# A change to a kernel

A Trainium2 kernel in raw Bass. Each change is traced through the code before it is run; then its result is given, and at the end why.

## The inputs

From the reference program:

~~~python
kernel_name = 'mk_gps_d1_gnn_r16_032e58'
~~~

The reference program's inputs, by name, type and shape:

~~~text
x: float32 [3125, 256]
src: int32 [103125]
dst: int32 [103125]
edge_type_8: int32 [103125]
L0_gnn_weights: float32 [3, 8, 256, 256]
L0_gnn_roots: float32 [3, 256, 256]
L0_gnn_biases: float32 [3, 256]
L0_mix_W_qkv: float32 [256, 384]
L0_mix_W_out: float32 [128, 256]
L0_mix_b_out: float32 [256]
L0_ffn_Wr: float32 [256, 8]
L0_ffn_br: float32 [8]
L0_ffn_ln_g: float32 [8, 256]
L0_ffn_ln_b: float32 [8, 256]
L0_ffn_W1: float32 [8, 256, 1024]
L0_ffn_b1: float32 [8, 1024]
L0_ffn_W2: float32 [8, 1024, 256]
L0_ffn_b2: float32 [8, 256]
~~~

## The kernel

This version passes the check below. Parts that the changes do not touch are left out, as marked.

~~~python
import concourse.bass as bass
from concourse import mybir
from contextlib import ExitStack
F32 = mybir.dt.float32
I32 = mybir.dt.int32
U32 = mybir.dt.uint32
ALU = mybir.AluOpType
ACT = mybir.ActivationFunctionType
AXX = mybir.AxisListType.X
P = 128
N_NODES, D = 3125, 256
KD = D // P
NT = -(-N_NODES // P)
# ... lines 14 to 17 left out
REL, LAYERS = 8, 3
# ... lines 19 to 22 left out
REAL_TILES = -(-EDGES // P)
SPAN = 34
SPANS = -(-REAL_TILES // SPAN)
STEP = SPAN // 2
HALVES = (range(0, STEP // 2), range(STEP // 2, STEP))
STEPS = 2 * SPANS
ETILES = REAL_TILES
LAST_TILES = ETILES - (STEPS - 1) * STEP
assert 0 < LAST_TILES <= len(HALVES[0])
TURNS = 2 * STEPS - 1
# ... lines 33 to 47 stand in the diff
FULL_R = (EDGES - FULL_C * P * P) // P
REST = EDGES - FULL_C * P * P - FULL_R * P
# ... lines 50 to 53 left out
EXP, HF = 8, 1024
HC = HF // P
TOK = TG * P
TOPK = 2
# ... lines 58 to 64 stand in the diff
def gps_layer(nc, x, src, dst, etype, gw, groots, gbias, wqkv, wout, bout,
              Wr, br, ln_g, ln_b, W1, b1, W2, b2, out):
    ctx = ExitStack()
    with ctx:
        ctx.enter_context(nc.allow_non_contiguous_dma(reason="short bias and window columns"))
        def sb(name, shape, dt=F32):
            return ctx.enter_context(nc.sbuf_tensor(name, shape, dt))
        y_dram = [nc.dram_tensor(f"y_dram{i}", (NP * REL, D), F32).ap() for i in range(2)]
        xs_dram = nc.dram_tensor("xs_dram", (XS_T * P, D), F32).ap()
        ys_dram = nc.dram_tensor("ys_dram", (XS_T * P, D), F32).ap()
        b1_dram = nc.dram_tensor("b1_dram", (EXP, HF), F32).ap()
        win_dram = nc.dram_tensor("win_dram", (EC * P,), I32).ap()
        xtok = sb("xtok", [P, NT, D])
        hT_all = sb("hT_all", [P, NP, KD])
        ident = sb("ident", [P, P])
        ones = sb("ones", [P, P])
        zcol = sb("zcol", [P, 1])
# ... lines 82 to 87 left out
        zrow = sb("zrow", [P, D])
# ... lines 89 to 95 left out
        def carve(n):
            a = arena[:, used[0]:used[0] + n]
            used[0] += n
            assert used[0] <= ARENA, used[0]
            return a
# ... lines 101 to 109 left out
        idx_ring = carve(STEP).bitcast(I32)
        wrel = carve(KD * REL * D).rearrange("p (k n) -> p k n", k=KD)
        wroot = carve(KD * D).rearrange("p (k n) -> p k n", k=KD)
        ybuf = carve(4 * 512).rearrange("p (c n) -> p c n", c=4)
        stage = carve(TG * KD * P).rearrange("p (c k n) -> p c k n", c=TG, k=KD)
        xnt = carve(TG * D).rearrange("p (c n) -> p c n", c=TG)
        wqkv_sb = carve(KD * 3 * HID).rearrange("p (k n) -> p k n", k=KD)
        wout_sb = carve(D)
        bout_sb = carve(D)
        mark = used[0]
        e_src = carve(EC * P).bitcast(I32).rearrange("p (c n) -> p c n", c=EC)
        e_dst = carve(EC * P).bitcast(I32).rearrange("p (c n) -> p c n", c=EC)
        e_typ = carve(EC * P).bitcast(I32).rearrange("p (c n) -> p c n", c=EC)
        e_dstf = carve(EC * P).rearrange("p (c n) -> p c n", c=EC)
        e_idx = carve(EC * P).rearrange("p (c n) -> p c n", c=EC)
        e_loc = carve(EC * P).rearrange("p (c n) -> p c n", c=EC)
        e_in = carve(EC * P).rearrange("p (c n) -> p c n", c=EC)
        e_win = carve(EC)
        e_wini = carve(EC).bitcast(I32)
        e_viol = carve(2)
# ... lines 130 to 135 stand in the diff
        vtok = carve(NP).rearrange("p (t n) -> p t n", t=NT)
        ktok = carve(2 * P).rearrange("p (c n) -> p c n", c=2)
# ... lines 138 to 141 left out
        mctx = carve(D)
        used[0] = 0
        w2a = carve(EXP * HC * D).rearrange("p (q e n) -> p q (e n)", e=EXP, q=HC)
# ... lines 145 to 153 stand in the diff
        pr = carve(NT * EXP).rearrange("p (t e) -> p t e", t=NT)
        hit = [carve(NT * EXP).rearrange("p (t e) -> p t e", t=NT) for _ in range(TOPK)]
# ... lines 156 to 166 left out
        slot_exp = carve(XS_T).bitcast(I32)
        slot_expf = carve(XS_T)
        spos = carve(NT)
        ytok = carve(TG * D).rearrange("p (c n) -> p c n", c=TG)
        yT = carve(TG * KD * P).rearrange("p (c k n) -> p c k n", c=TG, k=KD)
        used[0] -= TG * KD * P
        before = carve(NT * EXP).rearrange("p (t e) -> p t e", t=NT)
        tile_cnt = carve(EXP * NT).rearrange("p (e t) -> p e t", t=NT)
        upto = carve(EXP * NT).rearrange("p (e t) -> p e t", t=NT)
        past = carve(XS_T * EXP).rearrange("p (s e) -> p s e", s=XS_T)
        sgT, turned_y, yrow = yT[:, 0, :, :], yT[:, 1, :, :], ytok[:, 0, :]
        hflat = hT_all[:, :, :].rearrange("p n k -> p (n k)")
        hrow = hflat[:, 0:HF]
        hTq = hflat[:, HF:2 * HF].rearrange("p (q n) -> p q n", q=HC)
        b1t = [hflat[:, (2 + i) * HF:(3 + i) * HF] for i in range(2)]
        b2t = [hflat[:, 4 * HF + i * D:4 * HF + (i + 1) * D] for i in range(2)]
# ... lines 183 to 185 left out
        back = [w2a[:, q, 0:TG * D].rearrange("p (j d) -> p j d", j=TG) for q in range(4)]
        bank = [ctx.enter_context(nc.psum_tensor(f"bank{i}", [P, 512], F32)) for i in range(8)]
        names = """x_in edge_in gb_in wrel_in mixw_in ffw_in win_out win_in out_st
            const pads edges_made edge_turned edge_back viol_sum flag_set node_ready
            var_made sd_made xn_made xn_turned stage_full
            y_mm y_act y_dve node_mm root_out qkv_out
# ... lines 192 to 198 stand in the diff
        s_gath = [ctx.enter_context(nc.semaphore(f"gath{j}")) for j in range(STEP)]
        s_yst = [ctx.enter_context(nc.semaphore(f"y_stored{c}")) for c in range(4)]
        s_wexp = [ctx.enter_context(nc.semaphore(f"w{c}_in")) for c in (1, 2)]
        s_xs = [ctx.enter_context(nc.semaphore(f"xs_in{c}")) for c in range(2)]
# ... lines 203 to 206 left out
        def wait(eng, s, v):
            if isinstance(v, int) and v <= 0:
                return
            eng.wait_ge(S[s] if isinstance(s, str) else s, v)
        def wait_apart(eng, s, v):
            wait(eng, s, v)
            eng.nop(nofuse=True)
        def steps(eng, n, body):
            body(0)
            with eng.Fori(1, n) as i:
                body(i)
        def edge_loop(span, eng):
            span(0, ())
            span(1, ())
            span(2, ((0, ALONE),))
# ... lines 222 to 230 stand in the diff
            return (i + (STEPS - (j >= LAST_TILES)) * l + 1) * 16
        def features(t):
# ... lines 233 to 240 left out
        def _(sp):
# ... lines 242 to 246 left out
                    sp.dma_start(wrel[:, k, :].rearrange("p (r n) -> p r n", r=REL), w_rel[l][:, k]).then_inc(S["wrel_in"], 16)
                sp.dma_start(wroot, w_root[l]).then_inc(S["wrel_in"], 16)
# ... lines 249 to 255 stand in the diff
                sp.dma_start(e[:, 0:FULL_C, :], a[0:at0].rearrange("(c p l) -> p c l", p=P, l=P)).then_inc(S["edge_in"], 16)
                sp.dma_start(e[0:FULL_R, FULL_C, :], a[at0:at1].rearrange("(p l) -> p l", l=P)).then_inc(S["edge_in"], 16)
# ... lines 258 to 263 left out
            for a, b in ((gcols, ln_g.rearrange("e (k p) -> p e k", p=P)), (bcols, ln_b.rearrange("e (k p) -> p e k", p=P))):
                for e in range(EXP):
# ... lines 266 to 272 stand in the diff
            sp.dma_start(win_row[0:1, :], win_dram.rearrange("(o n) -> o n", o=1)).then_inc(S["win_in"], 16)
            for l in range(LAYERS):
                yd = y_dram[l % 2].rearrange("(t p r) d -> p t (r d)", p=P, r=REL)
                def store(t):
                    for c in range(4):
                        wait(sp, "y_act" if c % 2 == 0 else "y_dve", 2 * NT * l + 2 * t + c // 2 + 1)
# ... lines 279 to 286 left out
            sp.wait_ge(S["mix_add"], NT)
            sp.wait_ge(S["node_mm"], NT * LAYERS)
# ... lines 289 to 296 stand in the diff
                             W2.rearrange("e (q p) n -> q p e n", p=P)[q]).then_inc(s_wexp[1], 16)
            sp.wait_ge(S["b1_st"], 16)
            sp.wait_ge(S["slots_made"], 2)
            sp.wait_ge(S["scat_st"], 16 * TOPK * NT)
            def load_rows(s, c):
                sp.dma_start(xs[c], xs_dram.rearrange("(t p) d -> p t d", p=P)[:, bass.ds(s, 1), :].rearrange("p o d -> p (o d)")).then_inc(s_xs[c], 16)
            def load_bias(s, c):
                e = sp.value_load(slot_exp[0:1, bass.ds(s, 1)], min_val=0, max_val=EXP - 1)
                sp.dma_start(b1t[c], b1_dram[bass.ds(e, 1), :].to_broadcast([P, HF])).then_inc(s_bias[c], 16)
                sp.dma_start(b2t[c], b2[bass.ds(e, 1), :].to_broadcast([P, D])).then_inc(s_bias[c], 16)
# ... lines 307 to 319 stand in the diff
            feed(0)
            with sp.Fori(1, SLOT_T // 2) as i:
# ... lines 322 to 328 stand in the diff
                if g < NG - 1:
                    sp.dma_start(out[g * TOK:(g + 1) * TOK, :].rearrange("(t p) d -> p t d", p=P), xtok[:, g * TG:(g + 1) * TG, :]).then_inc(S["out_st"], 16)
# ... lines 331 to 335 left out
        def _(pool):
# ... lines 337 to 343 left out
            nc.gpsimd.memset(zrow[:, :], 0.0).then_inc(S["const"], 1)
# ... lines 345 to 347 left out
            nc.gpsimd.iota(e_span, [[P, EC]], base=0, channel_multiplier=1).then_inc(S["const"], 1)
            nc.gpsimd.memset(ident[:, :], 0.0).then_inc(S["const"], 1)
# ... lines 350 to 368 left out
            pool.wait_ge(S["zero_st"], 32)
            pool.wait_ge(S["slots_made"], 1)
# ... lines 371 to 374 left out
            for c in range(2):
                pool.wait_ge(s_ys[c], 16 * (SLOT_T // 2))
            for g in range(NG):
                for c in range(TOPK):
                    b = (2 * g + c) % 4
                    if g >= 2:
                        pool.wait_ge(S["combined"], TOPK * TG * (g - 1))
# ... lines 382 to 385 left out
        def _(act):
# ... lines 387 to 392 left out
            def ring(l, i, h):
                half = HALVES[h]
                first = isinstance(i, int) and i == 0
                wait(act, "tile_mm", ETILES * l if first else ETILES * l + STEP * i + half[-1] + 1 - STEP)
                nc.scalar.copy(idx_ring[:, half[0]:half[-1] + 1],
                               idx_i[:, bass.ds(STEP * i + half[0], len(half))]).then_inc(S["ix_ready"], 1)
            def y_even(l, t, c):
                wait(act, "y_mm", 4 * NT * l + 4 * t + c + 1)
                wait(act, s_yst[c], 16 * (NT * l + t))
                nc.scalar.copy(ybuf[:, c, :], bank[c][:, :]).then_inc(S["y_act"], 1)
# ... lines 403 to 407 left out
            def relu(l, t):
                act.wait_ge(S["node_ready"], NT * (l - 1) + t + 1)
# ... lines 410 to 416 left out
            def first_nodes(i):
                for j in range(TG):
# ... lines 419 to 421 left out
                    nc.scalar.copy(stage[:, j, :, :], bank[6 + j % 2][:, 0:D].rearrange("p (k n) -> p k n", k=KD)).then_inc(S["stage_full"], 1)
# ... lines 423 to 430 left out
            def sigmoid(t):
                act.wait_ge(S["node_ready"], NT * (LAYERS - 1) + t + 1)
# ... lines 433 to 438 left out
            def y_back(t):
                wait(act, "y_turned", t + 1)
                wait(act, "router_mm", t)
                nc.scalar.copy(turned_y, bank[2][:, 0:D].rearrange("p (k n) -> p k n", k=KD)).then_inc(S["y_out"], 1)
# ... lines 443 to 447 left out
            def scale_w1(e):
                act.wait_ge(S["b1_mm"], 1)
                nc.scalar.activation(w1a[:, 1, e * HF:(e + 1) * HF], w1a[:, 1, e * HF:(e + 1) * HF], ACT.Copy,
                                     scale=gcols[:, e, 1:2]).then_inc(S["w_scaled"], 1)
# ... lines 452 to 457 left out
            for l in range(LAYERS):
                outside = act.value_load(flag[0:1, 0:1], min_val=0, max_val=1)
                final = l == LAYERS - 1
                with act.If(outside < 1):
# ... lines 462 to 468 stand in the diff
                                ring(l, 2 * m + 1, 0)
                            if u == HALVES[1][-1] and not is_last(m):
                                ring(l, 2 * m + 1, 1)
                            if final and is_last(m) and u in SCALE_AT:
                                scale_w1(SCALE_AT[u])
                            for t, at in nodes:
                                if final:
                                    if at.get(u + 2) == 0:
                                        sigmoid(t)
                                    if at.get(u) in (1, 2):
                                        deviation(t, at[u] - 1)
                                    if at.get(u) == 3:
                                        y_back(t)
                                else:
                                    if at.get(u + 2) == 0:
                                        relu(l + 1, t)
                                    if at.get(u) in (0, 2):
                                        y_even(l + 1, t, at[u])
                                    if at.get(u) == 4:
                                        root_back(l + 1, t)
                    edge_loop(span, act)
# ... lines 490 to 505 left out
            act.wait_ge(S["router_in"], 1)
            nc.scalar.activation(pr, lg, ACT.Exp).then_inc(S["router_exp"], 1)
            def rows_back(n, c):
                act.wait_ge(S["xs_turned"], n + 1)
                nc.scalar.copy(xsT[c], bank[0][:, 0:D].rearrange("p (k n) -> p k n", k=KD)).then_inc(S["xs_back"], 1)
# ... lines 511 to 516 left out
            def slot(i):
                for c in range(2):
                    s = 2 * i + c
                    act.wait_ge(S["hid_turned"], 2 * s + 2)
                    nc.scalar.copy(hTq[:, HC // 2:HC, :], bank[4][:, :].rearrange("p (q n) -> p q n", q=HC // 2)).then_inc(S["hid_back_s"], 1)
# ... lines 522 to 528 left out
        def _(dve):
            chain = [0]
            def link(ins):
                chain[0] += 1
                ins.then_inc(S["chain_v"], 1)
                dve.wait_ge(S["chain_v"], chain[0])
            def fence():
                link(nc.vector.memset(zcol[:, :], 0.0))
            def row_stats(rows):
# ... lines 538 to 543 left out
                nc.vector.tensor_scalar(mv[:, :, 1], mv[:, :, 1], EPS, None, ALU.add).then_inc(S["var_made"], 1)
            dve.wait_ge(S["const"], 9)
            link(nc.vector.tensor_scalar(node_in[:, :], pad_pos[:, 0, :], float(N_NODES), None, ALU.is_lt))
            link(nc.vector.tensor_scalar(rstd2[:, :], node_in[:, :], -1.0, 1.0, ALU.mult, ALU.add))
            link(nc.vector.tensor_scalar(pad_pos[:, 1, :], pad_pos[:, 0, :], float(SLOTS + P - (NT - 1) * P), None, ALU.add))
            link(nc.vector.tensor_scalar(pad_pos[:, 0, :], pad_pos[:, 0, :], float(SLOTS - (NT - 1) * P), None, ALU.add))
            link(nc.vector.tensor_tensor(pad_pos[:, :, :], pad_pos[:, :, :], rstd2[:, :].unsqueeze(1).to_broadcast([P, TOPK, NT]), ALU.mult))
# ... lines 551 to 554 left out
            nc.vector.scalar_tensor_tensor(out=e_idx, in0=e_src, scalar=float(REL), in1=e_typ, op0=ALU.mult, op1=ALU.add)
            link(nc.vector.tensor_reduce(out=e_win, in_=e_dstf, op=ALU.min, axis=AXX))
            link(nc.vector.tensor_scalar(e_win, e_win, float(NP - WIN), None, ALU.min))
            nc.vector.tensor_copy(e_wini, e_win).then_inc(S["edges_made"], 1)
            link(nc.vector.tensor_tensor(e_loc, e_dstf, e_win.unsqueeze(2).to_broadcast([P, EC, P]), ALU.subtract))
            nc.vector.memset(zcol[:, :], 0.0).then_inc(S["edges_made"], 1)
            link(nc.vector.tensor_scalar(e_in, e_dstf, NO_NODE / 2, None, ALU.is_lt))
# ... lines 562 to 573 stand in the diff
            link(nc.vector.tensor_reduce(out=e_viol[:, 1:2], in_=e_late, op=ALU.add, axis=AXX))
            nc.vector.tensor_tensor(e_viol[:, 0:1], e_viol[:, 0:1], e_viol[:, 1:2], ALU.add).then_inc(S["edges_made"], 1)
# ... lines 576 to 579 left out
            def y_odd(l, t, c):
                wait(dve, "y_mm", 4 * NT * l + 4 * t + c + 1)
                wait(dve, s_yst[c], 16 * (NT * l + t))
                nc.vector.tensor_copy(ybuf[:, c, :], bank[c][:, :]).then_inc(S["y_dve"], 1)
# ... lines 584 to 602 left out
            def mix_key(t):
                dve.wait_ge(S["k_turned"], t + 1)
                nc.vector.tensor_copy(ktok[:, t % 2, :], bank[t % 2][:, 0:P]).then_inc(S["k_out"], 1)
            def mix_context():
# ... lines 607 to 610 left out
                for h in range(HEADS):
                    r = slice(h * DH, (h + 1) * DH)
                    last = nc.vector.tensor_copy(ctxT[r, r], bank[2][r, r])
                last.then_inc(S["ctx_out"], 1)
                dve.wait_ge(S["mctx_mm"], 1)
                nc.vector.tensor_scalar(mctx, bank[3][:, 0:D], krec, None, ALU.mult).then_inc(S["mctx_out"], 1)
            def mix_node(t):
                dve.wait_ge(S["mix_mm"], t + 1)
                nc.vector.tensor_tensor(xtok[:, t, :], xtok[:, t, :], bank[t % 2][:, 0:D], ALU.add).then_inc(S["mix_add"], 1)
# ... lines 620 to 624 left out
            def x2_node(t):
                wait(dve, "xn2_made", t)
                wait(dve, "sg_turned", t + 1)
                nc.vector.tensor_tensor(tile_of(xtok, t), tile_of(xtok, t), bank[1][:, 0:D], ALU.add).then_inc(S["sg_add"], 1)
# ... lines 629 to 631 left out
                nc.vector.tensor_scalar(mv[:, 0, 1:2], mv[:, 0, 1:2], EPS, None, ALU.add).then_inc(S["x2_var"], 1)
            def y_node(t):
# ... lines 634 to 641 left out
                nc.vector.tensor_scalar(mv2[:, 0, 1:2], mv2[:, 0, 1:2], EPS, None, ALU.add).then_inc(S["x2_var"], 1)
# ... lines 643 to 646 left out
                                        rstd2[:, 0:1], ALU.subtract, ALU.mult).then_inc(S["xn2_made"], 1)
            def final_node(t):
# ... lines 649 to 669 stand in the diff
                with dve.If(outside < 1):
                    def hot(i, half):
                        nc.vector.tensor_tensor(
                            onehot[:, half[0]:half[-1] + 1, :],
                            iota_w[:, 0:WIN].unsqueeze(1).to_broadcast([P, len(half), WIN]),
                            dloc[:, bass.ds(STEP * i + half[0], len(half))].unsqueeze(2).to_broadcast([P, len(half), WIN]),
                            ALU.is_equal).then_inc(S["hot_ready"], 1)
                    def span(m, nodes):
# ... lines 678 to 687 stand in the diff
                            for h, half in enumerate(HALVES):
# ... lines 689 to 694 stand in the diff
                                    nc.vector.tensor_tensor(acc, acc, bank[5 + u % 2][:, 0:KD * WIN].rearrange("p (k n) -> p n k", k=KD),
                                                            ALU.add).then_inc(S["tile_add"], 1)
                                    for t, at in nodes:
                                        if final and at.get(u) == 1:
                                            x2_node(t)
                                        if final and at.get(u) == 2:
                                            y_node(t)
                                        if final and at.get(u) == 4:
# ... lines 703 to 718 stand in the diff
                        mix_max()
                    edge_loop(span, dve)
                    dve.wait_ge(S["tile_add"], ETILES * (l + 1))
                with dve.Else():
                    chain[0] = links
                    if l == 0:
                        mix_max()
                        for t in range(NT):
                            mix_key(t)
                        mix_context()
                        for t in range(NT):
                            mix_node(t)
                    with dve.Fori(0, ETILES) as n:
                        nc.vector.tensor_copy(gcol[:, 0:1], dabs[:, bass.ds(n, 1)]).then_inc(S["gen_hot"], 1)
                        with dve.Fori(0, NGW) as v:
                            g = (n + ETILES * l) * NGW + v
                            dve.wait_ge(S["gen_hot"], (n + ETILES * l) * (2 * NGW + 1) + v * 2 + 1)
                            nc.vector.tensor_scalar(ghot, iota_w[:, :], gcol[:, 0:1], None, ALU.is_equal).then_inc(S["gen_hot"], 1)
                            dve.wait_ge(S["gen_hot"], (n + ETILES * l) * (2 * NGW + 1) + v * 2 + 2)
                            nc.vector.tensor_scalar(gcol[:, 0:1], gcol[:, 0:1], float(-GWIN), None, ALU.add).then_inc(S["gen_hot"], 1)
                            dve.wait_ge(S["gen_mm"], g + 1)
                            for k in range(KD):
                                a = hT_all[:, bass.ds(v * GWIN, GWIN), k]
                                nc.vector.tensor_tensor(a, a, bank[5 + k][:, 0:GWIN], ALU.add).then_inc(S["gen_add"], 1)
                            dve.wait_ge(S["gen_add"], (g + 1) * KD)
# ... lines 744 to 749 stand in the diff
                    else:
                        with dve.Fori(0, INNER_T) as t:
                            y_odd(l + 1, t, 1)
                            y_odd(l + 1, t, 3)
                nc.vector.memset(zcol[:, :], 0.0).then_inc(S["layer_done"], 1)
                dve.wait_ge(S["layer_done"], l + 1)
                nc.vector.memset(zcol[:, :], 0.0).then_inc(S["node_ready"], NT - INNER_T)
                for t in range(INNER_T, NT):
                    if final:
# ... lines 759 to 762 left out
            bc = lambda a: a.unsqueeze(2).to_broadcast([P, NT, EXP])
            dve.wait_ge(S["router_mm"], NT)
            link(nc.vector.tensor_copy(lg, bank[3][:, 0:NT * EXP].rearrange("p (t e) -> p t e", t=NT)))
            link(nc.vector.tensor_reduce(out=rmax, in_=lg, op=ALU.max, axis=AXX))
            nc.vector.tensor_tensor(lg, lg, bc(rmax), ALU.subtract).then_inc(S["router_in"], 1)
            dve.wait_ge(S["router_exp"], 1)
            link(nc.vector.tensor_reduce(out=rsum, in_=pr, op=ALU.add, axis=AXX))
            link(nc.vector.reciprocal(rrec, rsum))
            link(nc.vector.tensor_tensor(pr, pr, bc(rrec), ALU.mult))
            for t in range(NT):
                last = nc.vector.max(top[:, t, :], pr[:, t, :])
            link(last)
            for t in range(NT):
                last = nc.vector.max_index(topi[:, t, :], top[:, t, :], pr[:, t, :])
# ... lines 777 to 786 left out
            nc.vector.tensor_tensor(chosen, chosen, real, ALU.mult).then_inc(S["sel_made"], 1)
            dve.wait_ge(S["sel_mm"], 2)
            link(nc.vector.tensor_copy(before, bank[5][:, 0:NT * EXP].rearrange("p (t e) -> p t e", t=NT)))
            link(nc.vector.tensor_copy(tile_cnt, bank[6][:, 0:NT * EXP].rearrange("p (t e) -> p e t", t=NT)))
            for e in range(EXP):
                last = nc.vector.tensor_tensor_scan(upto[:, e, :], ones[:, 0:NT], tile_cnt[:, e, :], 0.0, ALU.mult, ALU.add)
# ... lines 793 to 802 left out
            for c in range(TOPK):
# ... lines 804 to 807 left out
                link(ins) if c == 0 else ins.then_inc(S["slots_made"], 1)
# ... lines 809 to 811 left out
            nc.vector.tensor_scalar(slot_exp, slot_expf, float(EXP - 1), None, ALU.min).then_inc(S["slots_made"], 1)
            def hidden_in(s, c, n_bias):
                dve.wait_ge(s_bias[c], n_bias)
                wait(dve, "hid_turned", 2 * s)
                for h in range(2):
                    dve.wait_ge(S["hid_mm"], 2 * s + h + 1)
                    nc.vector.tensor_tensor(hrow[:, h * 512:(h + 1) * 512], bank[1 + h][:, :], b1t[c][:, h * 512:(h + 1) * 512],
                                            ALU.add).then_inc(S["hid_pre"], 1)
            def slot(i):
                for c in range(2):
                    s = 2 * i + c
                    dve.wait_ge(S["hid_turned"], 2 * s + 1)
                    nc.vector.tensor_copy(hTq[:, 0:HC // 2, :], bank[3][:, :].rearrange("p (q n) -> p q n", q=HC // 2)).then_inc(S["hid_back_v"], 1)
# ... lines 825 to 827 left out
                    nc.vector.tensor_tensor(orow[c], bank[5 + c][:, 0:D], b2t[c], ALU.add).then_inc(S["out_back"], 1)
            dve.wait_ge(S["scat_st"], 16 * TOPK * NT)
# ... lines 830 to 833 left out
            for g in range(NG):
                for c in range(TOPK):
# ... lines 836 to 839 left out
                    for j in range(TG):
                        t = g * TG + j
                        nc.vector.scalar_tensor_tensor(out=xtok[:, t, :], in0=back[b][:, j, :], scalar=top[:, t, c:c + 1],
                                                       in1=xtok[:, t, :], op0=ALU.mult, op1=ALU.add).then_inc(S["combined"], 1)
        @block.tensor
        def _(pe):
# ... lines 846 to 855 left out
            def y_piece(l, t, j, c):
                wait(pe, "y_act" if c % 2 == 0 else "y_dve", 2 * NT * l + 2 * t + c // 2 - 1)
# ... lines 858 to 900 left out
            def mix_key(t):
                if t == 0:
                    pe.wait_ge(S["kexp_made"], 1)
                    pe.wait_ge(S["y_act"], 2 * NT)
                if t < NT:
                    rows = P if t < NT - 1 else LAST
                    if t >= 2:
                        pe.wait_ge(S["k_out"], t - 1)
                    nc.tensor.transpose(bank[t % 2][0:rows, 0:P], kT[:, t * P:t * P + rows], ident[:, :]).then_inc(S["k_turned"], 1)
                if t >= 1:
                    rows = P if t < NT else LAST
                    pe.wait_ge(S["k_out"], t)
                    nc.tensor.matmul(bank[2][:, 0:P], vtok[0:rows, t - 1, :], ktok[0:rows, (t - 1) % 2, :],
                                     start=t == 1, stop=t == NT).then_inc(S["ctx_mm"], 1)
# ... lines 915 to 929 stand in the diff
                    wait(pe, "sg_add", t)
                    for k in range(KD):
                        m = nc.tensor.transpose(bank[1][:, k * P:(k + 1) * P], sgT[:, k, :], ident[:, :])
                    m.then_inc(S["sg_turned"], 1)
                if p == 3:
                    wait(pe, "y_made", t + 1)
                    wait(pe, "y_out", t)
                    for k in range(KD):
                        m = nc.tensor.transpose(bank[2][:, k * P:(k + 1) * P], yrow[:, k * P:(k + 1) * P], ident[:, :])
                    m.then_inc(S["y_turned"], 1)
                if p == 4:
# ... lines 941 to 944 left out
                    nc.tensor.matmul(o, ones[0:1, :], br_sb[0:1, :], start=False, stop=True).then_inc(S["router_mm"], 1)
# ... lines 946 to 961 stand in the diff
                    pe.wait_ge(S["y_act"], 2 * NT * LAYERS)
                    pe.wait_ge(S["y_dve"], 2 * NT * LAYERS)
                    pe.wait_ge(S["root_out"], KD * NT * LAYERS)
                else:
                    pe.wait_ge(S["wrel_in"], 48 * (l + 2))
                outside = pe.value_load(flag[0:1, 0:1], min_val=0, max_val=1)
                with pe.If(outside < 1):
                    def span(m, nodes):
                        for a in range(2):
                            i = 2 * m + a
                            for j in range(LAST_TILES if a and is_last(m) else STEP):
                                u = a * STEP + j
                                if j in (HALVES[0][0], HALVES[1][0]):
                                    wait(pe, "hot_ready", TURNS * l + 2 * i + (1 if j == 0 else 2))
                                wait(pe, s_gath[j], gathered(l, i, j))
                                wait(pe, "tile_add", ETILES * l + SPAN * m + u - 1)
                                for k in range(KD):
                                    mm = nc.tensor.matmul(bank[5 + u % 2][:, k * WIN:(k + 1) * WIN], gath[:, j, k * P:(k + 1) * P],
                                                          onehot[:, j, :], start=True, stop=True)
                                mm.then_inc(S["tile_mm"], 1)
# ... lines 982 to 994 stand in the diff
                    if l == 0:
                        for t in range(NT + 1):
                            mix_key(t)
                        mix_context()
                        for t in range(NT):
                            mix_node(t)
                    def windows(i, tiles):
                        for j in range(tiles):
                            n = ETILES * l + i * STEP + j
                            pe.wait_ge(s_gath[j], gathered(l, i, j))
                            pe.nop(nofuse=True)
                            with pe.Fori(0, NGW) as v:
# ... lines 1007 to 1013 left out
                    with pe.Fori(0, STEPS - 1) as i:
                        windows(i, STEP)
# ... lines 1016 to 1019 left out
                    if final:
# ... lines 1021 to 1026 stand in the diff
                                node_piece(l + 1, t, p)
                for t in range(INNER_T, NT):
                    for p in range(5):
                        final_piece(t, p) if final else node_piece(l + 1, t, p)
            pe.wait_ge(S["sel_made"], 1)
            flat = chosen.rearrange("p t e -> p (t e)")
            nc.tensor.matmul(bank[5][:, 0:NT * EXP], tri[:, :], flat, start=True, stop=True).then_inc(S["sel_mm"], 1)
            nc.tensor.matmul(bank[6][:, 0:NT * EXP], ones[:, :], flat, start=True, stop=True).then_inc(S["sel_mm"], 1)
            def turn_rows(s, c):
                wait(pe, "xs_back", s)
                pe.wait_ge(s_xs[c], 16 * (s // 2 + 1) if isinstance(s, int) else 0)
                for k in range(KD):
                    m = nc.tensor.transpose(bank[0][:, k * P:(k + 1) * P], xs[c][:, k * P:(k + 1) * P], ident[:, :])
                m.then_inc(S["xs_turned"], 1)
            def hidden(s, c):
                e = pe.value_load(slot_exp[0:1, bass.ds(s, 1)], min_val=0, max_val=EXP - 1)
                pe.wait_ge(S["xs_back"], s + 1)
                for h in range(2):
                    wait(pe, "hid_pre", 2 * s + h - 1)
                    for k in range(KD):
                        m = nc.tensor.matmul(bank[1 + h][:, :], xsT[c][:, k, :], w1a[:, k, bass.ds(e * HF + h * 512, 512)],
                                             start=k == 0, stop=k == KD - 1)
                    m.then_inc(S["hid_mm"], 1)
            def slot(i):
                for c in range(2):
                    s = 2 * i + c
                    for h in range(2):
                        pe.wait_ge(S["hid_act"], 2 * s + h + 1)
                        wait(pe, "hid_back_s" if h else "hid_back_v", s)
                        for q in range(HC // 2):
                            m = nc.tensor.transpose(bank[3 + h][:, q * P:(q + 1) * P], hrow[:, h * 512 + q * P:h * 512 + (q + 1) * P], ident[:, :])
# ... lines 1058 to 1060 left out
                    pe.wait_ge(s_xs[c], i * 16 + 32)
                    for k in range(KD):
                        m = nc.tensor.transpose(bank[0][:, k * P:(k + 1) * P], xs[c][:, k * P:(k + 1) * P], ident[:, :])
                    m.then_inc(S["xs_turned"], 1)
# ... lines 1065 to 1068 left out
                    for q in range(HC):
                        m = nc.tensor.matmul(bank[5 + c][:, 0:D], hTq[:, q, :], w2a[:, q, bass.ds(e * D, D)],
                                             start=q == 0, stop=q == HC - 1)
# ... lines 1072 to 1078 stand in the diff
            hidden(0, 0)
            slot(0)
            with pe.Fori(1, SLOT_T // 2) as i:
# ... lines 1082 to 1085 left out
def kernel(**inputs):
# ... lines 1087 to 1096 left out
    args.append(nc.dram_tensor("out_0_dram", (N_NODES, D), _mybir.dt.float32, kind="ExternalOutput").ap())
# ... lines 1098 to 1100 left out
~~~

## The check

Each version is built for the chip and then run in the instruction-level simulator with its race detector on. The run must end, and the outputs must be finite and agree with the reference within bounds. A version can fail by a data race, a semaphore race, a deadlock, NaN or inf, wrong values, a read of memory that it has not written, or a refusal by the build. The simulator fills memory that was never written with NaN and refuses most reads of bytes that still belong to an earlier tile.

## Change 1, to the kernel above

~~~diff
--- before.py
+++ after.py
@@ -33,15 +33,19 @@
 SPAN_INV = -(-(1 << 16) // SPAN)
 assert all(n * SPAN_INV >> 16 == n // SPAN for n in range(-(-ETILES // P) * P))
 CATCH_UP = 12
-LATE_HALF = (SPANS - 1) * SPAN + STEP
+BEFORE_LAST = SPANS - 2
 INNER_T = SPANS
 assert INNER_T == NT - 1
+LAST_READY = 13
 ALONE = {7: 0, 12: 1, 17: 2, 22: 3, 26: 4}
 EARLY = {2: 0, 3: 1, 4: 2, 5: 3, 6: 4}
-LATER = {18: 0, 19: 1, 20: 2, 21: 3, 22: 4}
+LATER = {18: 0, 20: 1, 22: 2, 24: 3, 26: 4}
+AT_LAST = {LAST_READY + 1 + p: p for p in range(5)}
+READY = ((ALONE, 0), (EARLY, 0), (LATER, STEP), (AT_LAST, LAST_READY))
 MIX_AT = 8
-assert MIX_AT + NT < SPAN
-FOLD_AT = {8: 0, 11: 1, 14: 2, 24: 3, 26: 4, 28: 5, 30: 6, 32: 7}
+MIX_HALF = 13
+assert MIX_AT + NT < SPAN and 2 * MIX_HALF < SPAN
+FOLD_AT = {8 + 3 * e: e for e in range(8)}
 SCALE_AT = {2 * e: e for e in range(8)}
 EC = -(-ETILES // P)
 FULL_C = EDGES // (P * P)
@@ -58,7 +62,7 @@
 SLOT_T = (TOPK * N_NODES + EXP * (P - 1)) // P
 SLOT_T += SLOT_T % 2
 SLOTS = SLOT_T * P
-XS_T = SLOT_T + 2
+XS_T = SLOT_T + 3
 EPS = 1e-5
 ARENA = 38300
 FFW = 2 * EXP + 3
@@ -130,6 +134,7 @@
         e_late = carve(EC)
         e_span = carve(EC).bitcast(I32)
         e_caught = carve(EC)
+        e_final = carve(EC)
         used[0] = mark
         qT = carve(NP)
         kT = carve(NP)
@@ -145,9 +150,8 @@
         w1a = carve(EXP * KD * HF).rearrange("p (k e n) -> p k (e n)", e=EXP, k=KD)
         gcols = carve(EXP * KD).rearrange("p (e k) -> p e k", e=EXP)
         bcols = carve(EXP * KD).rearrange("p (e k) -> p e k", e=EXP)
-        bsel = carve(EXP * KD * EXP).rearrange("p (e k f) -> p e k f", e=EXP, k=KD)
-        b1_sb = carve(HF)
-        xnt_b1 = b1_sb
+        fold_sb = carve(EXP * HC)
+        b1_sb = carve(P)
         wr_sb = carve(KD * EXP).rearrange("p (k n) -> p k n", k=KD)
         br_sb = carve(EXP)
         lg = carve(NT * EXP).rearrange("p (t e) -> p t e", t=NT)
@@ -192,7 +196,7 @@
             ix_ready tile_mm hot_ready tile_add gen_hot gen_mm gen_add layer_done
             kmax_made kexp_made k_turned k_out ctx_mm ctx_out mctx_mm mctx_out mix_mm mix_add
             sg_made sg_turned sg_add x2_var x2_sd norm_step y_made y_turned y_out xn2_made
-            router_mm router_in router_exp b1_mm b1_out b1_st sel_made sel_mm slots_made w_scaled bsel_made zero_st
+            router_mm router_in router_exp b1_mm b1_cols b1_turned b1_out b1_st sel_made sel_mm slots_made w_scaled zero_st
             scat_st xs_turned xs_back hid_mm hid_pre hid_act hid_turned hid_back_v hid_back_s out_mm out_back
             combined chain_v""".split()
         S = {n: ctx.enter_context(nc.semaphore(n)) for n in names}
@@ -222,9 +226,14 @@
             with eng.Fori(3, CATCH_UP) as m:
                 span(m, ((m - 2, ALONE),))
             span(CATCH_UP, ((CATCH_UP - 2, EARLY), (CATCH_UP - 1, LATER)))
-            with eng.Fori(CATCH_UP + 1, SPANS - 1) as m:
+            with eng.Fori(CATCH_UP + 1, BEFORE_LAST) as m:
                 span(m, ((m - 1, ALONE),))
-            span(SPANS - 1, ((SPANS - 2, EARLY), (SPANS - 1, LATER)))
+            span(BEFORE_LAST, ((BEFORE_LAST - 1, EARLY), (BEFORE_LAST, LATER)))
+            span(SPANS - 1, ((SPANS - 1, AT_LAST),))
+        def ready_at(at):
+            return [u for a, u in READY if a is at][0]
+        def is_step(l, m, layer, step):
+            return l == layer and isinstance(m, int) and m == step
         def is_last(m):
             return isinstance(m, int) and m == SPANS - 1
         def gathered(l, i, j):
@@ -249,7 +258,7 @@
             layer_weights(0)
             sp.wait_ge(S["const"], 9)
             sp.dma_start(xs_dram.rearrange("(t p) d -> p t d", p=P), zrow[:, :].unsqueeze(1).to_broadcast([P, XS_T, D])).then_inc(S["zero_st"], 16)
-            sp.dma_start(ys_dram[SLOTS:XS_T * P, :].rearrange("(t p) d -> p t d", p=P), zrow[:, :].unsqueeze(1).to_broadcast([P, TOPK, D])).then_inc(S["zero_st"], 16)
+            sp.dma_start(ys_dram[SLOTS:XS_T * P, :].rearrange("(t p) d -> p t d", p=P), zrow[:, :].unsqueeze(1).to_broadcast([P, XS_T - SLOT_T, D])).then_inc(S["zero_st"], 16)
             sp.wait_ge(S["pads"], 4)
             at0, at1 = FULL_C * P * P, FULL_C * P * P + FULL_R * P
             for a, e in ((src, e_src), (dst, e_dst), (etype, e_typ)):
@@ -266,7 +275,7 @@
                     sp.dma_start(a[:, e, :], b[:, e, :]).then_inc(S["ffw_in"], 16)
             sp.dma_start(wr_sb, Wr.rearrange("(k p) n -> p k n", p=P)).then_inc(S["ffw_in"], 16)
             sp.dma_start(br_sb[0:1, :], br.rearrange("(o n) -> o n", o=1)).then_inc(S["ffw_in"], 16)
-            sp.dma_start(b1_sb[0:EXP, :], b1).then_inc(S["ffw_in"], 16)
+            sp.dma_start(b1_sb[0:EXP * HC, :], b1.rearrange("e (q p) -> (e q) p", p=P)).then_inc(S["ffw_in"], 16)
             sp.wait_ge(S["edges_made"], 1)
             sp.dma_start(win_dram.rearrange("(c p) -> p c", p=P), e_wini).then_inc(S["win_out"], 16)
             sp.wait_ge(S["win_out"], 16)
@@ -289,8 +298,8 @@
             for k in range(KD):
                 sp.dma_start(w1a[:, k, :].rearrange("p (e n) -> p e n", e=EXP),
                              W1.rearrange("e (k p) n -> k p e n", p=P)[k]).then_inc(s_wexp[0], 16)
-            sp.wait_ge(S["b1_out"], 2)
-            sp.dma_start(b1_dram, xnt_b1[0:EXP, :]).then_inc(S["b1_st"], 16)
+            sp.wait_ge(S["b1_out"], 1)
+            sp.dma_start(b1_dram.rearrange("e (q p) -> (e q) p", p=P), b1_sb[0:EXP * HC, :]).then_inc(S["b1_st"], 16)
             sp.wait_ge(S["layer_done"], LAYERS)
             for q in range(HC):
                 sp.dma_start(w2a[:, q, :].rearrange("p (e n) -> p e n", e=EXP),
@@ -307,13 +316,13 @@
             for c in range(2):
                 load_rows(c, c)
                 load_bias(c, c)
+            sp.wait_ge(S["xs_turned"], 1)
+            load_rows(2, 0)
             def feed(i):
                 for c in range(2):
                     s = 2 * i + c
-                    sp.wait_ge(S["xs_turned"], s + 1)
-                    load_rows(s + 2, c)
-                for c in range(2):
-                    s = 2 * i + c
+                    sp.wait_ge(S["xs_turned"], s + 2)
+                    load_rows(s + 3, 1 - c)
                     sp.wait_ge(S["out_back"], s + 1)
                     sp.dma_start(ys_dram[0:SLOTS, :].rearrange("(t p) d -> p t d", p=P)[:, bass.ds(s, 1), :].rearrange("p o d -> p (o d)"), orow[c]).then_inc(s_ys[c], 16)
                     load_bias(s + 2, c)
@@ -322,7 +331,7 @@
                 feed(i)
             for c in range(2):
                 sp.wait_ge(s_ys[c], 16 * (SLOT_T // 2))
-                sp.wait_ge(s_xs[c], 16 * (SLOT_T // 2 + 1))
+                sp.wait_ge(s_xs[c], 16 * (SLOT_T // 2 + 2 - c))
                 sp.wait_ge(s_bias[c], 32 * (SLOT_T // 2 + 1))
             for g in range(NG):
                 sp.wait_ge(S["combined"], TOPK * TG * (g + 1))
@@ -462,7 +471,7 @@
                     def span(m, nodes):
                         ring(l, 2 * m, 0)
                         ring(l, 2 * m, 1)
-                        if l == 0 and isinstance(m, int) and m == 0:
+                        if is_step(l, m, 0, 0):
                             mix_exp()
                         for u in range(ETILES - SPAN * m if is_last(m) else SPAN):
                             if u == HALVES[0][-1]:
@@ -562,12 +571,15 @@
             link(nc.vector.scalar_tensor_tensor(out=e_in, in0=e_loc, scalar=float(WIN), in1=e_in, op0=ALU.is_ge, op1=ALU.mult))
             link(nc.vector.tensor_reduce(out=e_viol[:, 0:1], in_=e_in.rearrange("p c n -> p (c n)"), op=ALU.add, axis=AXX))
             link(nc.vector.tensor_scalar(e_caught, e_span, float(CATCH_UP * SPAN), None, ALU.is_ge))
-            link(nc.vector.tensor_scalar(e_late, e_span, float(LATE_HALF), None, ALU.is_ge))
+            link(nc.vector.tensor_scalar(e_late, e_span, float(BEFORE_LAST * SPAN + STEP), None, ALU.is_ge))
             link(nc.vector.tensor_tensor(e_caught, e_caught, e_late, ALU.add))
+            link(nc.vector.tensor_scalar(e_final, e_span, float((SPANS - 1) * SPAN + LAST_READY), None, ALU.is_ge))
             link(nc.vector.tensor_scalar(e_late, e_span, float(SPAN_INV), None, ALU.mult))
             link(nc.vector.tensor_copy(e_span, e_late))
             link(nc.vector.tensor_scalar(e_span, e_span, 16, None, ALU.arith_shift_right))
             link(nc.vector.tensor_tensor(e_late, e_span, e_caught, ALU.add))
+            link(nc.vector.tensor_scalar(e_late, e_late, float(SPANS), None, ALU.min))
+            link(nc.vector.tensor_tensor(e_late, e_late, e_final, ALU.add))
             link(nc.vector.tensor_scalar(e_late, e_late, float(P), float(-P), ALU.mult, ALU.add))
             link(nc.vector.tensor_scalar(e_late, e_late, float(NP - WIN), None, ALU.min))
             link(nc.vector.tensor_tensor(e_late, e_win, e_late, ALU.is_lt))
@@ -649,21 +661,18 @@
                 x2_node(t)
                 y_node(t)
                 xn2_node(t)
+            def b1_columns():
+                dve.wait_ge(S["b1_mm"], 1)
+                nc.vector.tensor_copy(fold_sb, bank[4][:, 0:EXP * HC]).then_inc(S["b1_cols"], 1)
             def b1_back():
-                dve.wait_ge(S["b1_mm"], 1)
-                for h in range(2):
-                    nc.vector.tensor_copy(xnt_b1[0:EXP, h * 512:(h + 1) * 512], bank[4 if h == 0 else 7][0:EXP, :]).then_inc(S["b1_out"], 1)
+                dve.wait_ge(S["b1_turned"], 1)
+                nc.vector.tensor_tensor(b1_sb[0:EXP * HC, :], b1_sb[0:EXP * HC, :], bank[7][0:EXP * HC, 0:P],
+                                        ALU.add).then_inc(S["b1_out"], 1)
             def scale_w1(e):
                 nc.vector.tensor_scalar(w1a[:, 0, e * HF:(e + 1) * HF], w1a[:, 0, e * HF:(e + 1) * HF], gcols[:, e, 0:1], None,
                                         ALU.mult).then_inc(S["w_scaled"], 1)
             for l in range(LAYERS):
                 final = l == LAYERS - 1
-                if final:
-                    dve.wait_ge(S["ffw_in"], 16 * FFW)
-                    link(nc.vector.memset(bsel, 0.0))
-                    for e in range(EXP):
-                        last = nc.vector.tensor_copy(bsel[:, e, :, e], bcols[:, e, :])
-                    last.then_inc(S["bsel_made"], 1)
                 dve.wait_ge(S["root_out"], KD * NT * (l + 1))
                 outside = dve.value_load(flag[0:1, 0:1], min_val=0, max_val=1)
                 links = chain[0]
@@ -678,10 +687,6 @@
                         for a in range(2):
                             i = 2 * m + a
                             tiles = LAST_TILES if a and is_last(m) else STEP
-                            for t, at in nodes:
-                                if a == (at is LATER):
-                                    dve.wait_ge(S["tile_add"], ETILES * l + i * STEP)
-                                    nc.vector.memset(zcol[:, :], 0.0).then_inc(S["node_ready"], 1)
                             _, wins = nc.values_load_multi_w_load_instructions(
                                 win_row[0:1, bass.ds(STEP * i, tiles)], engines=(dve.engine,), min_val=0, max_val=NP - WIN,
                                 skip_runtime_bounds_check_because="clamped when they were made")
@@ -689,6 +694,10 @@
                                 for j in half[:tiles - half[0]] if tiles > half[0] else ():
                                     u = a * STEP + j
                                     n = ETILES * l + SPAN * m + u
+                                    for t, at in nodes:
+                                        if u == ready_at(at):
+                                            dve.wait_ge(S["tile_add"], n)
+                                            nc.vector.memset(zcol[:, :], 0.0).then_inc(S["node_ready"], 1)
                                     wait(dve, "tile_mm", n + 1)
                                     wait(dve, "tile_add", n)
                                     acc = hT_all[:, bass.ds(wins[j], WIN), :]
@@ -703,16 +712,22 @@
                                             xn2_node(t)
                                         if not final and at.get(u) in (1, 3):
                                             y_odd(l + 1, t, at[u])
-                                    if l == 0 and isinstance(m, int) and m < 2 and 0 <= u - MIX_AT < NT:
-                                        (mix_key if m == 0 else mix_node)(u - MIX_AT)
+                                    if is_step(l, m, 0, 0) and 0 <= u - MIX_AT < NT:
+                                        mix_key(u - MIX_AT)
+                                    if is_step(l, m, 0, 1) and u % 2 and u // 2 < MIX_HALF:
+                                        mix_node(u // 2)
+                                    if is_step(l, m, 1, 0) and u % 2 and u // 2 < NT - MIX_HALF:
+                                        mix_node(MIX_HALF + u // 2)
+                                    if is_step(l, m, 2, CATCH_UP) and u == SPAN - 2:
+                                        b1_columns()
+                                    if is_step(l, m, 2, CATCH_UP) and u == SPAN - 1:
+                                        b1_back()
                                     if final and is_last(m) and u in SCALE_AT:
                                         scale_w1(SCALE_AT[u])
                                 if not (is_last(m) and a + h):
                                     hot(i + 1, half)
-                        if l == 0 and isinstance(m, int) and m == 0:
+                        if is_step(l, m, 0, 0):
                             mix_context()
-                        if final and isinstance(m, int) and m == CATCH_UP:
-                            b1_back()
                     for half in HALVES:
                         hot(0, half)
                     if l == 0:
@@ -744,6 +759,7 @@
                     nc.vector.memset(zcol[:, :], 0.0).then_inc(S["node_ready"], INNER_T)
                     if final:
                         steps(dve, INNER_T, final_node)
+                        b1_columns()
                         b1_back()
                         for e in range(EXP):
                             scale_w1(e)
@@ -915,15 +931,18 @@
             def mix_context():
                 pe.wait_ge(S["ctx_out"], 1)
                 nc.tensor.matmul(bank[3][:, 0:D], ctxT, wout_sb, start=True, stop=True).then_inc(S["mctx_mm"], 1)
-            def mix_node(t):
+            def mix_node(t, in_second=False):
                 if t == 0:
                     pe.wait_ge(S["mctx_out"], 1)
+                if t == MIX_HALF:
+                    pe.wait_ge(S["y_act"], 2 * NT * 2 if in_second else 2 * NT)
+                    pe.wait_ge(S["y_dve"], 2 * NT * 2 if in_second else 2 * NT)
                 if t >= 2:
                     pe.wait_ge(S["mix_add"], t - 1)
                 nc.tensor.matmul(bank[t % 2][:, 0:D], qT[:, t * P:(t + 1) * P], mctx, start=True, stop=False)
                 nc.tensor.matmul(bank[t % 2][:, 0:D], ones[0:1, :], bout_sb[0:1, :], start=False, stop=True).then_inc(S["mix_mm"], 1)
-                if t == NT - 1:
-                    pe.wait_ge(S["mix_add"], NT)
+                if t in (MIX_HALF - 1, NT - 1):
+                    pe.wait_ge(S["mix_add"], t + 1)
             def final_piece(t, p):
                 if p == 0:
                     wait(pe, "sg_made", t + 1)
@@ -946,16 +965,15 @@
             def fold(e):
                 if e == 0:
                     pe.wait_ge(s_wexp[0], 16 * KD)
-                    pe.wait_ge(S["bsel_made"], 1)
-                for h in range(2):
-                    o = bank[4 if h == 0 else 7][0:EXP, :]
+                for q in range(HC):
                     for k in range(KD):
-                        nc.tensor.matmul(o, bsel[:, e, k, :], w1a[:, k, e * HF + h * 512:e * HF + (h + 1) * 512],
-                                         start=e == 0 and k == 0, stop=False)
-                    if e == EXP - 1:
-                        m = nc.tensor.matmul(o, ident[0:EXP, 0:EXP], b1_sb[0:EXP, h * 512:(h + 1) * 512], start=False, stop=True)
+                        m = nc.tensor.matmul(bank[4][:, e * HC + q:e * HC + q + 1], w1a[:, k, e * HF + q * P:e * HF + (q + 1) * P],
+                                             bcols[:, e, k:k + 1], start=k == 0, stop=k == KD - 1)
                 if e == EXP - 1:
                     m.then_inc(S["b1_mm"], 1)
+            def fold_turn():
+                pe.wait_ge(S["b1_cols"], 1)
+                nc.tensor.transpose(bank[7][0:EXP * HC, 0:P], fold_sb, ident[:, :]).then_inc(S["b1_turned"], 1)
             for l in range(LAYERS):
                 final = l == LAYERS - 1
                 if final:
@@ -982,13 +1000,17 @@
                                 for t, at in nodes:
                                     if u in at:
                                         final_piece(t, at[u]) if final else node_piece(l + 1, t, at[u])
-                                if l == 0 and isinstance(m, int) and m == 0 and 0 <= u - MIX_AT <= NT:
+                                if is_step(l, m, 0, 0) and 0 <= u - MIX_AT <= NT:
                                     mix_key(u - MIX_AT)
-                                if l == 0 and isinstance(m, int) and m == 1 and 0 <= u - MIX_AT < NT:
-                                    mix_node(u - MIX_AT)
-                                if final and isinstance(m, int) and m == CATCH_UP and u in FOLD_AT:
+                                if is_step(l, m, 0, 1) and u % 2 and u // 2 < MIX_HALF:
+                                    mix_node(u // 2)
+                                if is_step(l, m, 1, 0) and u % 2 and u // 2 < NT - MIX_HALF:
+                                    mix_node(MIX_HALF + u // 2, in_second=True)
+                                if is_step(l, m, 2, CATCH_UP) and u in FOLD_AT:
                                     fold(FOLD_AT[u])
-                        if l == 0 and isinstance(m, int) and m == 0:
+                                if is_step(l, m, 2, CATCH_UP) and u == SPAN - 1:
+                                    fold_turn()
+                        if is_step(l, m, 0, 0):
                             mix_context()
                     edge_loop(span, pe)
                 with pe.Else():
@@ -1021,6 +1043,7 @@
                         steps(pe, INNER_T, final_pieces)
                         for e in range(EXP):
                             fold(e)
+                        fold_turn()
                     else:
                         with pe.Fori(0, INNER_T) as t:
                             for p in range(5):
@@ -1072,7 +1095,7 @@
                     m.then_inc(S["out_mm"], 1)
             pe.wait_ge(S["slots_made"], 2)
             pe.wait_ge(S["w_scaled"], 2 * EXP)
-            pe.wait_ge(S["b1_out"], 2)
+            pe.wait_ge(S["b1_out"], 1)
             pe.wait_ge(s_wexp[1], 16 * HC)
             turn_rows(0, 0)
             turn_rows(1, 1)
~~~

### Trace

1. The diff in order.
- Constants: `LATE_HALF` becomes `BEFORE_LAST`; new `LAST_READY`, `AT_LAST`, `READY`, `MIX_HALF`; `LATER` and `FOLD_AT` are respaced; `XS_T` is `SLOT_T + 3`.
- Arena: `e_final` added; `bsel` gone; `fold_sb` is 64 columns; `b1_sb` shrinks to 128.
- Semaphores: `bsel_made` goes; `b1_cols` and `b1_turned` come.
- `edge_loop`: the last node gets its own span.
- SP: zero store of three tiles, b1 load and store as 64 x 128, `b1_out` 1, xs rows fetched three ahead.
- ACT: only the `is_step` spelling.
- DVE: the late rule, `b1_columns`/`b1_back`, removal of the `ffw_in` wait and bsel block, node_ready moved to a tile, mix_node split over layers 0 and 1.
- PE: mix_node waits, fold into bank 4 columns, `fold_turn` into bank 7.

2. Node schedule. NT = 25, so SPANS = 24 and BEFORE_LAST = 22. Span 12 takes nodes 10 and 11, spans 13 to 21 take 12 to 20, span 22 takes 21 and 22, span 23 takes 23. Node 24 comes from the tail loop. Every node appears once and in order.

3. Late rule. For span m < 12 the bound is P*(m-1), for node m-2. For m from 13 it is P*m. In span 22 from u = 17 it is 23P. In span 23 the sum 25 is cut to 24, giving 23P, and from u = 13 `e_final` makes it 24P. Each matches the node released there. The later clamp at `NP - WIN` is unchanged, and WIN is left out.

4. Can ACT deadlock in the last span? ACT takes `at.get(u + 2) == 0` at u = 12 and waits for node 23. DVE releases it at u == 13 after `tile_add` n. The ring calls for the first step come at the head of the span, before that wait, so tiles up to 13 are already fed. EDGES is left out, so LAST_TILES lies in 1 to 8; `AT_LAST` ends at u = 18 and needs at least 2, which the printed lines do not settle.

5. Mix split. Layer 0, m = 1, u = 1, 3 .. 25 gives t = 0..12; layer 1, m = 0, u = 1 .. 23 gives t = 13..24. Do banks 0 and 1 still hold y pieces at t = 13? PE waits `y_act` and `y_dve` for `2 * NT * 2` = 100, which covers layers 0 and 1. After t = 12 and t = 24 PE waits for `mix_add` t + 1, so later y pieces follow the reads. W1 lands over the old arena only after SP's `mix_add` NT.

6. Row feed. Buffer 0 gets rows 0, 2, then 4 at feed(0), c = 1; buffer 1 gets 1, then 3 at c = 0. Row 2 waits `xs_turned` 1, row 3 waits 2, row 4 waits 3: each follows the transpose of the row it replaces. PE in slot i waits `i*16 + 32`: row 2 brings buffer 0 to 32, row 3 brings buffer 1 to 32, row 4 brings buffer 0 to 48. The last load is row SLOT_T + 2, inside XS_T. Final counts are SLOT_T/2 + 2 and + 1, equal to `SLOT_T // 2 + 2 - c`. `xs_turned` reaches SLOT_T + 2 against SP's last wait of SLOT_T + 1. This part holds.

7. Fold arithmetic. Column e*8+q of bank 4 is the sum over k of W1[e][k, q*128+p] * beta[e,k]; the transpose puts it at row (e q), column p, as `b1_sb` is loaded. Does `start=k == 0` for each column destroy others? The Trainium skill (PSUM) says first_mm clears bits over the bank and not data; each column's group is finished before the next opens, so the values stay.

8. Handshake. PE ends fold 7 at u = 29 (8 + 21). DVE runs `b1_columns` at u = 32, PE transposes at u = 33 after that tile's matmul, and DVE's `b1_back` at u = 33 waits `b1_turned`. No cycle appears. `b1_out` is now incremented once and both waiters ask for 1. The Else path has the same order.

9. Removed block. It held `dve.wait_ge(S["ffw_in"], 16 * FFW)` besides the bsel work. The DMAs counted on `ffw_in` write `gcols`, `bcols`, `wr_sb`, `br_sb`, `b1_sb`, 19 in all, which is FFW. Who orders the readers now?
- PE `fold` reads `bcols` directly. Its waits are `s_wexp[0]` 16 * KD and nothing else; formerly `bsel_made` carried DVE's wait to PE.
- DVE `b1_back` reads and overwrites `b1_sb` after `b1_turned` only.
- `scale_w1` on DVE reads `gcols` with no wait; on ACT after `b1_mm`, which comes from PE.
- The router matmul reads `br_sb`.

10. Does `s_wexp[0]` stand in for it? SP issues the W1 loads on the queue that issued the ffw loads, after `mix_add` and `node_mm`. The Trainium skill (DMA) states that completion is not FIFO per issuing engine and that two DMAs through the same engine are not ordered; the ordering available is the full completion count. Waiting for later SP transfers such as `win_out` or `s_wexp` is therefore not a wait for the full count of `ffw_in`.

11. Is another `ffw_in` wait printed? The SP stretch from `mix_add` to the W1 loads has none, the PE layer head waits y_act, y_dve, root_out or wrel_in, and DVE's layer head now goes straight to `root_out`. Lines 279-286, 453-457, 576-579, 846-855 and 941-944 are left out and could hold one; no printed line does.

12. Space: the FFW part shrinks (bsel 128 and 896 of `b1_sb` go, 64 comes), so the arena cannot overflow there. `fold_sb` is written by `b1_columns` before the transpose reads it.

13. Weighing. Indices, counts and bank handshakes hold on paper. The fault with support in printed lines is the lost `ffw_in` wait: PE reads `bcols` in `fold(0)`, and DVE updates `b1_sb`, with no wait for `ffw_in` before them. The bytes would in practice have landed long before, so values would be right, but the race detector should report unordered accesses. The remaining doubt is a wait in an unprinted line. The forecast is a data race.

Verdict before the run: it fails with a data race (chance of passing: 36 in 100).

### Result

The version failed with a semaphore race.

~~~text
SemaphoreRace: The program ends on core 0 but no engine of the core is ordered after these semaphore increments. Wait for each on core 0 before the program ends (a plain Pool drain also waits for Pool's own DMAs):
  semaphore $105 ffw_in: SP (I-94) (incremented it to 288), SP (I-95) (incremented it to 304)
~~~

## Trying a fix

Steps 9 to 11 found the fault. `ffw_in` at 288 is the eighteenth load, `br_sb`; 304 is the nineteenth, `b1_sb`. Removing DVE's wait for `16 * FFW` left both increments unordered. Restoring that wait at the final layer's head orders DVE, then PE through `tile_add`, then ACT through `b1_mm`.

~~~diff
--- before.py
+++ after.py
@@ -674,4 +674,6 @@
             for l in range(LAYERS):
                 final = l == LAYERS - 1
+                if final:
+                    dve.wait_ge(S["ffw_in"], 16 * FFW)
                 dve.wait_ge(S["root_out"], KD * NT * (l + 1))
                 outside = dve.value_load(flag[0:1, 0:1], min_val=0, max_val=1)
~~~

All nineteen loads add up to 304, the value awaited, and the wait stands before both branches of the final layer, so either path is ordered after the loads. SP issues them before any layer work, as in the passing kernel, so no new cycle is likely. PE reaches `fold(0)` only after DVE's final-layer increments. A second fault could still show in the respaced schedule or in left-out lines, notably whether the last span has enough tiles for `AT_LAST`. Chance of passing: 84 in 100.

The patched version passed the check.

The run confirms that the restored wait clears the message and that no second fault shows; the patched version was not run on a chip. It cures the fault and gives up only DVE's entry into the final layer without `ffw_in`. The first try's "PE through `tile_add`" holds for the `If` branch; in `Else`, PE's wait for `y_made` should carry the order, though the line that increments it is left out. "Before any layer work" is false: `layer_weights(0)` is issued earlier.

## Why change 1 failed

The rule that decides the case comes from the message: before the program ends, some engine of the core must be ordered after each increment that a DMA makes to a semaphore. Before the change, DVE's wait at the final layer's head did this, and `bsel_made` passed the order to PE's `fold`. Why no data race came first, the message does not say. It names only the increments of the `br_sb` and `b1_sb` loads, so it does not show that the reads of `bcols` were unordered.

In the printed lines `b1_back` reads `b1_sb` after `b1_turned`, which goes back to `fold`'s wait for `s_wexp[0]` and to none for `ffw_in`. The Trainium skill (DMA) names a transfer's own full completion count as the order an author has, and says that placing two on the same queue is not a substitute. Whether stale operands could be read here was not tried.

The trace in hindsight. Steps 9 to 11 found the deleted wait and its readers, and their count of 19 is right. Step 13 went wrong: "the race detector should report unordered accesses". It assumed that the lost wait must surface as a clash of memory accesses, and never asked what the check says about the semaphore itself. The printed diff raised that question: `ffw_in` keeps all its `then_inc(S["ffw_in"], 16)` lines while the only printed wait for it goes, which fits the semaphore race that the check lists beside the data race. Step 13 could have weighed that beside a data race. The patched version passed with the schedule, row feed and fold of steps 2 to 8 unchanged, so the doubt of step 4 about the last span brought no fault in this check.

To carry over. When a removed block holds a DMA semaphore's wait, look for what else orders the readers after those transfers, and some engine after every increment before the program ends. Another wait for the full count, placed before the readers, does both; without any such order the readers can race, and this check also reports the increments left over at the end.
